# A change to a kernel

A Trainium2 kernel in raw Bass. Each change is traced through the code before it is run; then its result is given, and at the end why.

## The inputs

The reference program's inputs, by name, type and shape:

~~~text
L0_attn_hidden: float32 [16, 256, 128]
L0_attn_W_ctrl: float32 [128, 864]
L0_attn_b_ctrl: float32 [864]
L0_attn_W_block: float32 [64, 2, 2]
L0_attn_qconv_w: float32 [128, 4]
L0_attn_kconv_w: float32 [128, 4]
L0_attn_vconv_w: float32 [128, 4]
L0_attn_rms_m_w: float32 [8]
L0_attn_rms_v_w: float32 [128]
L0_attn_W_out: float32 [256, 128]
L0_attn_b_out: float32 [128]
L0_ffn_w_gate: float32 [352, 128]
L0_ffn_w_up: float32 [352, 128]
L0_ffn_w_down: float32 [128, 352]
~~~

## The kernel

This version passes the check below. Parts that the changes do not touch are left out, as marked.

~~~python
import concourse.bass as bass
from concourse import mybir
from contextlib import ExitStack
NB, NT, D = 16, 256, 128
NH, HD = 16, 8
F = 352
TAPS = 4
CT = 32
EARLY = 10
NC = NT // CT
NM = CT // 2
NTOK = NB * CT
NG = NTOK // 128
QB = 16
HH = 8
LO = D // HH
NZ = 6
# ... lines 18 to 23 stand in the diff
    ALU, ACT, AX = mybir.AluOpType, mybir.ActivationFunctionType, mybir.AxisListType
    MUL, ADD, SUB = ALU.mult, ALU.add, ALU.subtract
    with ExitStack() as ctx:
        def sb(name, shape):
            return ctx.enter_context(nc.sbuf_tensor(name, shape, fp32))
        def bank(name):
            return ctx.enter_context(nc.psum_tensor(name, [128, 512], fp32))
# ... lines 31 to 34 left out
        ident = sb("ident", [128, 128])
# ... lines 36 to 52 left out
        w_os = sb("w_os", [128, 2, 128])
        bog_row = sb("bog_row", [1, 128])
        bout_row = sb("bout_row", [1, 128])
        NWQ = 6 * 128 + F
        HID = [sb(f"HID{p}", [128, NG * F]) for p in range(2)]
        HM = sb("HM", [128, NG * F])
        wq_src = HID[1][:, 0:NWQ]
        PQ = sb("PQ", [128, 2, NM, 128])
# ... lines 61 to 66 left out
        w_dn = sb("w_dn", [128, 3, 128])
        X = sb("X", [128, NG, 128])
        XR = sb("XR", [128, NG, 128])
        XN = [sb(f"XN{p}", [128, NG, 128]) for p in range(2)]
# ... lines 71 to 73 left out
        XH, XM = sb("XH", [128, 512]), sb("XM", [128, 512])
        xq_s = sb("xq_s", [128, 4, 512 // QB])
        XQT = sb("XQT", [128, 512])
        SG = [sb(f"SG{i}", [128, F]) for i in range(2)]
        h_s = sb("h_s", [128, 4, NG * F // QB])
        HQT = [sb(f"HQT{i}", [128, 3, 128]) for i in range(2)]
        GT = [sb(f"GT{p}", [128, 512]) for p in range(2)]
        GL = sb("GL", [128, 512])
        GG = sb("GG", [128, 512])
        V2, SM = sb("V2", [128, 512]), sb("SM", [128, 512])
        v_s = sb("v_s", [128, 2, NG])
        XNT = [sb(f"XNT{p}", [128, NB, CT]) for p in range(2)]
# ... lines 86 to 89 left out
        OC = sb("OC", [128, 2, NTOK])
        VSQ = V2
        LB = [sb(f"LB{p}", [128, LO, NZ, CT]) for p in range(2)]
# ... lines 93 to 126 stand in the diff
        x_in, xr_in, z_st, ro_st, oc_in, out_st = (sem(n) for n in (
            "x_loaded", "residual_loaded", "z_stored", "reads_stored", "outs_loaded", "out_stored"))
        lb_qkv, lb_in = two("relaid_qkv_loaded"), two("relaid_rest_loaded")
# ... lines 130 to 137 stand in the diff
        def num(ch):
            return 2 * ch[0] + ch[1]
        def move(ch, d):
            return ch[0] + (ch[1] + d) // 2, (ch[1] + d) % 2
        def past(value):
            return not isinstance(value, int) or value > 0
        def counts(eng, *values):
            return [x if isinstance(x, int) else eng.snap(eng.to_reg(x)) for x in values]
# ... lines 146 to 148 left out
        def run_chunks(eng, before, body, after):
# ... lines 150 to 155 left out
            for c in (NC - 2, NC - 1):
                body((c // 2, c % 2), c)
# ... lines 158 to 163 stand in the diff
            return ap.unsqueeze(axis).broadcast_to(shape)
# ... lines 165 to 173 left out
        def even(t, n):
            return t[:, :, n, 0:CT:2]
        def odd(t, n):
# ... lines 177 to 187 stand in the diff
            if past(NM * (c - 1)):
# ... lines 189 to 207 stand in the diff
            st = s["prepb"]
            tt(GA[p][:, :, :], a0, a1, MUL).then_inc(st, 1)
# ... lines 210 to 231 stand in the diff
                steps = steps_of(sp, ch)
                (n_out_ready,) = counts(sp, num(ch) + 1)
                sp.wait_ge(s["out_ready"], n_out_ready)
# ... lines 235 to 244 left out
            def store_rest(ch):
# ... lines 246 to 258 left out
                sp.dma_start(zscr[p, 1].rearrange("b c n t -> c n b t"),
# ... lines 260 to 266 stand in the diff
                if past(n_vec):
                    sp.wait_ge(s["vec"], n_vec)
                if past(n_prepb):
# ... lines 270 to 272 left out
            def load_rest(ch):
# ... lines 274 to 279 left out
                sp.dma_start(LB[p][:, :, 3:6, :].rearrange("q l n t -> q l (n t)"),
# ... lines 281 to 289 stand in the diff
                if past(n_vsq):
                    sp.wait_ge(s["vsq"], n_vsq)
                sp.dma_start(OC[:, 1, :].rearrange("c (b t) -> c b t", t=CT),
# ... lines 293 to 355 left out
        def _(pool):
# ... lines 357 to 381 left out
            def h_round(ch):
                c = num(ch)
                quant_round(HID[ch[1]][:, :], HM[:, :], s["qhd"], 6 * c + 6, s["qhp"], 4 * c)
                g.tensor_tensor(HID[ch[1]][:, :].rearrange("q (n b) -> q n b", b=QB), HID[ch[1]][:, :].rearrange("q (n b) -> q n b", b=QB),
                                bcast(h_s[:, 1, :], 2, QB), MUL).then_inc(s["qhp"], 1)
            def state_slot(p, m):
# ... lines 388 to 401 stand in the diff
                pool.wait_ge(s["state"], NM * c + NM)
                if past(2 * c):
                    pool.wait_ge(s["rd_red"], 2 * c)
# ... lines 405 to 447 left out
                g.tensor_tensor(Z[:, 5, :], RET[:, :], CAND[:, :], MUL).then_inc(s["rc_done"], 1)
# ... lines 449 to 452 left out
                g.tensor_tensor(Z[:, 3:5, :], Z[:, 3:5, :], bcast(UPD[:, :], 1, 2), MUL).then_inc(s["rotated"], 1)
# ... lines 454 to 465 left out
                g.tensor_tensor(SM[:, :], SM[:, :], GG[:, :], MUL).then_inc(s["outsum"], 1)
# ... lines 467 to 469 left out
            def before():
                g.memset(wq_src[:, 0:768], 0.0).then_inc(cst, 1)
                g.memset(ident[:, :], 0.0).then_inc(cst, 1)
                g.memset(ones_row[:, :], 1.0).then_inc(cst, 1)
                g.memset(ones_col[:, :], 1.0).then_inc(cst, 1)
                g.memset(eps[:, 0:1], 1e-5).then_inc(cst, 1)
# ... lines 476 to 484 stand in the diff
                g.affine_select(out=ident[:, :], in_=ident[:, :], compare_op=ALU.not_equal, fill=1.0, base=0,
                                pattern=[[-1, 128]], channel_multiplier=1).then_inc(cst, 1)
# ... lines 487 to 498 left out
            def body(ch, c):
                nxt, nxt2, prv, prv2 = move(ch, 1), move(ch, 2), move(ch, -1), move(ch, -2)
# ... lines 501 to 543 left out
        def _(act):
# ... lines 545 to 605 left out
            def evac_gates(ch):
# ... lines 607 to 619 left out
                a.activation(AB[:, :], PJ[1][0:32, :], ACT.Sigmoid, bias=b_all[0:32, 6:7]).then_inc(s["pj_evac"], 1)
            def out_gate(ch):
                (k, p), c = ch, num(ch)
# ... lines 623 to 629 stand in the diff
                if past(c):
                    act.wait_ge(s["ss_ready"], c)
                if past(c - 2):
                    act.wait_ge(s["rms_sum"], c - 2)
                a.activation(SQ[:, :, :], LB[p][:, :, 0:2, :].rearrange("q l n t -> q l (n t)"), ACT.Square)\
                    .then_inc(s["sq_ready"], 1)
# ... lines 636 to 643 stand in the diff
                act.wait_ge(z_st, 16 * c)
                for f in range(2):
                    act.wait_ge(s["pj_done"], 10 * c + 9 + f)
                    a.activation(Z[:, 3 + f, :], PJ[f][:, :], ACT.Copy).then_inc(s["f_evac"], 1)
            def copy_xqt(ch):
                c = num(ch)
# ... lines 650 to 656 stand in the diff
                if past(NG * c + t - 1):
                    act.wait_ge(s["hmul"], NG * c + t - 1)
                a.activation(SG[t % 2][:, :], GATE_B[:, 0:F], ACT.Silu).then_inc(s["sg"], 1)
            def copy_ht(ch, t):
                c = num(ch)
# ... lines 662 to 675 stand in the diff
                if past(6 * c):
                    act.wait_ge(s["reads"], 6 * c)
                a.activation(R[:, 1].rearrange("q m l -> q (m l)"), banks[1], ACT.Copy).then_inc(s["r_odd"], 1)
# ... lines 679 to 700 left out
            def vec_sqrt(ch):
                c = num(ch)
                act.wait_ge(s["fin_v"], c + 1)
                a.activation(v_s[:, 0, :], VV, ACT.Sqrt, bias=eps[:, 2:3]).then_inc(s["vsd"], 1)
            def vec_scale(ch):
                c = num(ch)
# ... lines 707 to 718 stand in the diff
                copy_xnt((0, 0))
# ... lines 720 to 740 left out
                for n in range(2):
# ... lines 742 to 749 stand in the diff
                    sine(nxt)
                    evac_gates(nxt)
                    evac_rotations(nxt)
# ... lines 753 to 755 left out
                if has(c, 1):
                    squares(nxt)
                if has(c, -1):
                    reads_odd(prv)
                if has(c, 2):
                    copy_xnt(nxt2)
                if has(c, 1):
                    norms_sqrt(nxt)
# ... lines 764 to 790 left out
                if has(c, 2):
# ... lines 792 to 797 stand in the diff
                    evac_rotations(nxt2)
                if has(c, -1):
                    for t in range(1, NG):
                        copy_ht(prv, t)
# ... lines 802 to 809 stand in the diff
            def after():
                last, last2 = (NC // 2 - 1, 1), (NC // 2 - 1, 0)
# ... lines 812 to 826 left out
        def _(dve):
# ... lines 828 to 892 left out
                v.tensor_tensor(HID[ch[1]][:, t * F:(t + 1) * F], SG[t % 2][:, :], UP_B[:, 0:F], MUL).then_inc(s["hmul"], 1)
            def inv_norms(ch):
                c = num(ch)
                dve.wait_ge(s["st_ready"], c + 1)
# ... lines 897 to 907 stand in the diff
                dve.wait_ge(s["pj_evac"], 8 * c + 2)
# ... lines 909 to 921 left out
            def vec_inv(ch):
                c = num(ch)
                dve.wait_ge(s["vsd"], c + 1)
                v.reciprocal(v_s[:, 1, :], v_s[:, 0, :]).then_inc(s["vinv"], 1)
            def final_sum(ch):
                c = num(ch)
# ... lines 928 to 934 stand in the diff
                dve.wait_ge(s["gg"], c + 1)
                v.tensor_tensor(SM[:, :], SM[:, :], GG[:, :], MUL).then_inc(s["outsum"], 1)
                dve.wait_ge(xr_in, 64 * c + 64)
                dve.wait_ge(s["outsum"], c + 1)
                v.tensor_tensor(SM[:, :], SM[:, :], XR[:, :, :].rearrange("q g d -> q (g d)"), ADD)\
                    .then_inc(s["out_ready"], 1)
# ... lines 941 to 997 stand in the diff
                ln_inverse((0, 0))
                dve.wait_ge(w_in, 32)
# ... lines 1000 to 1006 stand in the diff
                for j in (2, 1, 0):
                    dve.wait_ge(cact_d, 3 - j)
                    v.tensor_tensor(tap_sum[:, :, j], tap_sum[:, :, j + 1], conv_col[:, :, j], ADD).then_inc(cact_d, 1)
# ... lines 1010 to 1018 left out
                for n in range(2):
                    ins = v.tensor_scalar(w_os[:, n, :], w_o[:, n, :], rms_cols[:, n:n + 1], None, MUL)
# ... lines 1021 to 1038 left out
            def body(ch, c):
# ... lines 1040 to 1044 left out
                def fill(m):
# ... lines 1046 to 1060 left out
                        x_magic(ch)
# ... lines 1062 to 1068 stand in the diff
                            inv_norms(nxt)
# ... lines 1070 to 1077 left out
                    if end and m == 13:
# ... lines 1079 to 1087 stand in the diff
                last, last2 = (NC // 2 - 1, 1), (NC // 2 - 1, 0)
# ... lines 1089 to 1097 left out
        def _(pe):
            mm, tr = nc.tensor.matmul, nc.tensor.transpose
# ... lines 1100 to 1114 left out
            def project(ch, u, col, first=False):
# ... lines 1116 to 1119 left out
                if col < 0:
                    o = PJ[u % 2][:, :].rearrange("q (b t) -> q b t", t=CT)
                    mm(o, w_tap[:, u - 3, TAPS - 1, :], XNT[p][:, :, :], start=True, stop=False)
                    for j in range(TAPS - 1):
# ... lines 1124 to 1126 left out
                        ins = mm(o[:, :, back:], w, XNT[p][:, :, 0:CT - back], start=False, stop=(j == TAPS - 2))
                else:
                    w = 32 if col == W_AB else 128
                    ins = mm(PJ[u % 2][0:w, :].rearrange("q (b t) -> q b t", t=CT), w_all[:, col:col + w],
                             XNT[p][:, :, :], start=True, stop=True)
                ins.then_inc(s["pj_done"], 1)
            def rotate(ch):
                c = num(ch)
                for f in range(2):
                    turn(c, 8 + f)
                    pe.wait_ge(s["sc_ready"], c + 1)
                    mm(PJ[f][:, :], w_rot[:, f].rearrange("q g e -> q (g e)"), YA[:, :], start=True, stop=True)\
                        .then_inc(s["pj_done"], 1)
# ... lines 1140 to 1154 stand in the diff
                o = R_B[x]
                for i in range(HD):
                    pq = PQ[:, x].rearrange("q m (h i j) -> q m h i j", i=HD, j=HD)[:, :, :, i, :]
                    ins = mm(o.rearrange("q (m h j) -> q m h j", h=2, j=HD), ident[:, :], pq, start=(i == 0),
                             stop=(i == HD - 1 and x == 1))
                if x == 0:
                    ins = mm(o, ident[:, :], TD[:, :, :].rearrange("q m l -> q (m l)"), start=False, stop=True)
                ins.then_inc(s["rd_red"], 1)
            def reads_sum_last(ch, x, m0, m1):
                c = num(ch)
                if m0 == 0:
                    pe.wait_ge(s["f_evac"], 2 * NC)
                    pe.wait_ge(s["reads_early"], 1 if x else 3)
                else:
                    pe.wait_ge(s["reads"], 6 * c + (1 if x else 4))
                o = R_LAST[x][:, m0 * LO:m1 * LO]
                for i in range(HD):
                    pq = PQ[:, x, m0:m1].rearrange("q m (h i j) -> q m h i j", i=HD, j=HD)[:, :, :, i, :]
                    ins = mm(o.rearrange("q (m h j) -> q m h j", h=2, j=HD), ident[:, :], pq, start=(i == 0),
                             stop=(i == HD - 1 and x == 1))
                if x == 0:
                    ins = mm(o, ident[:, :], TD[:, m0:m1, :].rearrange("q m l -> q (m l)"), start=False, stop=True)
                if m1 == NM:
                    ins.then_inc(s["rd_red"], 1)
            def sumsq(ch):
# ... lines 1180 to 1185 left out
                for i in range(HD):
                    ins = mm(SS.rearrange("q (h t) -> q h t", h=2), ident[:, :],
# ... lines 1188 to 1190 left out
            def reads_meansq(ch):
# ... lines 1192 to 1195 left out
                for j in range(HD):
                    ins = mm(RM, ident[:, :], RS[:, :].rearrange("q (n j) -> q n j", j=HD)[:, :, j],
                             start=(j == 0), stop=(j == HD - 1))
                ins.then_inc(s["rms_sum"], 1)
            def gate_up(ch, t):
# ... lines 1201 to 1209 left out
                mm(UP_B[:, 0:F], XQT[:, t * 128:(t + 1) * 128], w_gu[:, 1, :], start=True, stop=True)\
                    .then_inc(s["gu"], 1)
            def down(ch, t):
# ... lines 1213 to 1236 stand in the diff
                c, p = num(ch), ch[1]
# ... lines 1238 to 1253 stand in the diff
            def final_vec(ch):
                c = num(ch)
                pe.wait_ge(s["gl"], c + 1)
                pe.wait_ge(s["vsq"], c + 1)
# ... lines 1258 to 1269 stand in the diff
                    if u == 3:
# ... lines 1271 to 1282 left out
                for n in range(2):
                    for t in range(3):
                        w = min(128, F - 128 * t)
                        ins = tr((GATE_B, UP_B)[n][:, 128 * t:128 * t + w],
                                 wq_src[0:w, (3 * n + t) * 128:(3 * n + t + 1) * 128], ident[0:w, 0:w])
# ... lines 1288 to 1294 stand in the diff
                if c == 0:
                    project(nxt, 6, W_UG)
                    project(nxt, 7, W_AB)
                    rotate(nxt)
                    pe.wait_ge(wt_ev, 3)
                if has(c, -1):
                    reads_sum(prv, 1)
                if has(c, 2):
                    transpose_xn(nxt2)
                if has(c, 1):
                    sumsq(nxt)
                transpose_xq(ch)
                if has(c, 2):
                    project(nxt2, *TURNS[0])
# ... lines 1309 to 1320 stand in the diff
                    reads_meansq(prv)
                if has(c, 2):
                    project(nxt2, *TURNS[4])
                if has(c, 2):
                    project(nxt2, *TURNS[5])
                    project(nxt2, *TURNS[6])
                if has(c, 1):
                    out_gate(nxt)
                if c == NC - 1:
                    reads_sum_last(ch, 1, 0, EARLY)
                if has(c, -1):
                    down(prv, 0)
# ... lines 1333 to 1362 left out
    ab = np.array([(off[6] + 2 * hh + hl, off[7] + 2 * hh + hl)[n] for hh in range(HH) for n in range(2) for hl in range(2)])
# ... lines 1364 to 1390 left out
    rscr = nc.dram_tensor("reads_scratch", (2, 2, 128, LO, CT), f).ap()
# ... lines 1392 to 1394 left out
~~~

## The check

Each version is built for the chip and then run in the instruction-level simulator with its race detector on. The run must end, and the outputs must be finite and agree with the reference within bounds. A version can fail by a data race, a semaphore race, a deadlock, NaN or inf, wrong values, a read of memory that it has not written, or a refusal by the build. The simulator fills memory that was never written with NaN and refuses most reads of bytes that still belong to an earlier tile.

## Change 1, to the kernel above

~~~diff
--- before.py
+++ after.py
@@ -18,6 +18,9 @@
 TWO_PI = 6.283185307179586
 ROUND_INT = 12582912.0
 QKV = 3
+VSLOTS = 8
+KPAIRS = 8
+PREP = 15
 def build(nc, hidden, wcols, bcols, conv_rows, conv_cols, wblk, wffn_gate, wffn_up, wffn_down,
           wout, rmsm_col, rmsv_col, b_og, b_out, out, zscr, abscr, rscr):
     fp32, i32 = mybir.dt.float32, mybir.dt.int32
@@ -93,34 +96,35 @@
         ABL = [sb(f"ABL{p}", [128, 4, CT]) for p in range(2)]
         SQ = sb("SQ", [128, LO, 2 * CT])
         sr = sb("sr", [128, 2, 2 * CT])
-        QK = [sb(f"QK{p}", [128, LO, 2, CT]) for p in range(2)]
-        PR = sb("PR", [128, 2, LO, NM])
+        Q = [sb(f"Q{p}", [128, 2, NM, LO]) for p in range(2)]
+        KK = [sb(f"KK{p}", [128, NM, 4, LO]) for p in range(2)]
+        PR = sb("PR", [128, 2, NM, LO])
         CQ = sb("CQ", [128, 2, 2, NM])
         BC = [sb(f"BC{p}", [128, 2, 2, NM]) for p in range(2)]
         GA = [sb(f"GA{p}", [128, 2, NM]) for p in range(2)]
         A1B0 = sb("A1B0", [128, 2, NM])
-        T1, T2 = sb("T1", [128, LO, NM]), sb("T2", [128, LO, NM])
-        KH = [sb(f"KH{p}", [128, NM, 2, LO]) for p in range(2)]
+        T1, T2 = sb("T1", [128, NM, LO]), sb("T2", [128, LO, NM])
         S = sb("S", [128, 2 * NM + 1, 2, HD, HD])
-        MP = sb("MP", [128, 2, LO, HD])
-        PD = sb("PD", [128, 2, 2, HD])
-        DT = [sb(f"DT{p}", [128, NM, 2, LO]) for p in range(2)]
-        OP = sb("OP", [128, 2, 128])
-        OS = sb("OS", [128, 128])
+        MP = sb("MP", [128, 2, 2, HD, HD])
+        DT = [sb(f"DT{p}", [128, NM, LO, 2]) for p in range(2)]
         VP = sb("VP", [128, LO, 3])
         R = sb("R", [128, 2, NM, LO])
         TD = sb("TD", [128, NM, LO])
         RS = SQ[:, :, :].rearrange("q l t -> q (l t)")[:, 0:2 * NM * LO]
         rq = sb("rq", [128, 64])
         RO = [sb(f"RO{p}", [128, LO, CT]) for p in range(2)]
-        VH = [sb(f"VH{p}", [128, HH, 3, CT]) for p in range(2)]
+        VH = [sb(f"VH{p}", [128, HH, 2, CT]) for p in range(2)]
         PJ = [bank("PJ0"), bank("PJ1")]
-        XT_B, GATE_B, UP_B, HT_B, M_B, V_B = (bank(n) for n in ("XT_B", "GATE_B", "UP_B", "HT_B", "M_B", "V_B"))
-        R_B = [XT_B[:, 0:256], HT_B[:, 0:256]]
+        GATE_B, UP_B, T_B, O_B, K_B, D_B = (bank(n) for n in ("GATE_B", "UP_B", "T_B", "O_B", "K_B", "D_B"))
+        R_B = [T_B[:, 256:512], T_B[:, 0:256]]
         R_LAST = [PJ[0][:, 0:256], PJ[1][:, 0:256]]
-        VV = HT_B[:, 400:400 + NG]
+        VV = T_B[:, 400:400 + NG]
         SS = GATE_B[:, F:F + 4 * CT]
-        RM = XT_B[:, 256:256 + 4 * NM]
+        RM = T_B[:, 0:4 * NM]
+        KB = K_B[:, :].rearrange("q (m v l) -> q m v l", v=4, l=LO)
+        OP = D_B[:, 0:256].rearrange("q (x n) -> q x n", x=2)
+        PD = D_B[:, 256:256 + 2 * LO].rearrange("q (l x) -> q l x", x=2)
+        VR = D_B[:, 288:288 + VSLOTS * 3 * HH].rearrange("q (t g f) -> q t g f", g=HH, f=3)
         w_in, wc_in, wf_in, cst, cv, cvd, cact, cact_d, wt_tr, wt_ev = (sem(n) for n in (
             "weights_loaded", "conv_weights_loaded", "ffn_weights_loaded", "consts_set", "weights_ready", "weights_scaled", "weights_rounded", "setup_steps",
             "wt_transposed", "wt_copied"))
@@ -130,8 +134,8 @@
         ab_in, ab_st = two("alpha_beta_loaded"), sem("alpha_beta_stored")
         zq_st, vo_st, ov_in = sem("z_qkv_stored"), sem("vec_stored"), sem("vec_outs_loaded")
         names = ("ln_stats ln_aggr ln_std ln_rstd xn_ready pj_done pj_evac f_evac n_ready f_ready sc_ready "
-                 "rc_done sq_ready ss_ready st_ready ri_ready prepb cq_ready reads_early rotated prod pred delta outer osum state gs "
-                 "vprod vec reads rd_red r_odd rsq rms_sum rms_sd rms_inv vsq fin_m fin_v vsd vinv v2 sm outsum out_ready "
+                 "rc_done sq_ready ss_ready st_ready ri_ready prepb cq_ready reads_early rotated prod pred delta outer decay state gs "
+                 "vprod vec vec_out kb vr_set reads rd_red r_odd rsq rms_sum rms_sd rms_inv vsq fin_m fin_v vsd vinv v2 sm outsum out_ready "
                  "qxd qxp xq_tr xqt gu sg hmul qhd qhp ht_tr ht dn gl gg og gt").split()
         s = {n: sem(n) for n in names}
         block = ctx.enter_context(nc.Block())
@@ -158,6 +162,8 @@
             after()
         def has(c, d):
             return c is None or 0 <= c + d < NC
+        def sums_bank(c):
+            return GATE_B if c == NC - 2 else UP_B if c == NC - 1 else O_B
         def bcast(ap, axis, n):
             shape = list(ap.shape)
             shape.insert(axis, n)
@@ -177,11 +183,15 @@
             return t[:, :, n, 1:CT:2]
         def heads(ap):
             return ap.rearrange("q (h i) m -> q h i m", i=HD)
+        def heads_m(ap):
+            return ap.rearrange("q m (h i) -> q m h i", i=HD)
         def coef(ap):
             return bcast(ap, 2, HD)
+        def coef_m(ap):
+            return bcast(ap.rearrange("q h m -> q m h"), 3, HD)
         def prepb_norm(eng, tt, ch):
             c, p = num(ch), ch[1]
-            base = 14 * c
+            base = PREP * c
             eng.wait_ge(s["ri_ready"], c + 1)
             if past(base):
                 eng.wait_ge(s["prepb"], base)
@@ -189,19 +199,20 @@
                 eng.wait_ge(s["state"], NM * (c - 1))
             if past(6 * (c - 2) + 4):
                 eng.wait_ge(s["reads"], 6 * (c - 2) + 4)
-            lb = LB[p][:, :, 0:2, :].rearrange("q (h i) n t -> q h i (n t)", i=HD)
-            tt(QK[p][:, :, :, :].rearrange("q (h i) n t -> q h i (n t)", i=HD), lb,
-                            bcast(sr[:, :, :], 2, HD), MUL).then_inc(s["prepb"], 1)
-            eng.wait_ge(s["prepb"], base + 1)
+            for n, out in ((0, Q[p][:, :, :, :].rearrange("q x m (h i) -> q h i m x", i=HD)),
+                           (1, KK[p][:, :, 0:2, :].rearrange("q m x (h i) -> q h i m x", i=HD))):
+                tt(out, LB[p][:, :, n, :].rearrange("q (h i) (m x) -> q h i m x", i=HD, x=2),
+                   bcast(sr[:, :, n * CT:n * CT + CT].rearrange("q h (m x) -> q h m x", x=2), 2, HD), MUL).then_inc(s["prepb"], 1)
+            eng.wait_ge(s["prepb"], base + 2)
             if past(c):
                 eng.wait_ge(s["cq_ready"], c)
-            qk = QK[p]
-            tt(PR[:, 0], odd(qk, 1), even(qk, 1), MUL).then_inc(s["prepb"], 1)
-            tt(PR[:, 1], even(qk, 0), even(qk, 1), MUL).then_inc(s["prepb"], 1)
+            k0, k1, q0 = KK[p][:, :, 0, :], KK[p][:, :, 1, :], Q[p][:, 0]
+            tt(PR[:, 0], k1, k0, MUL).then_inc(s["prepb"], 1)
+            tt(PR[:, 1], q0, k0, MUL).then_inc(s["prepb"], 1)
         def prepb_pair(eng, tt, ch):
             c, p = num(ch), ch[1]
-            base = 14 * c
-            qk, ab = QK[p], ABL[p]
+            base = PREP * c
+            ab = ABL[p]
             eng.wait_ge(ab_in[p], 16 * ch[0] + 16)
             a0, a1 = ab[:, 0:2, 0:CT:2], ab[:, 0:2, 1:CT:2]
             b0, b1 = ab[:, 2:4, 0:CT:2], ab[:, 2:4, 1:CT:2]
@@ -210,22 +221,22 @@
             tt(A1B0[:, :, :], a1, b0, MUL).then_inc(st, 1)
             eng.wait_ge(s["cq_ready"], c + 1)
             tt(BC[p][:, :, :, :], CQ[:, :, :, :], bcast(b0, 1, 2), MUL).then_inc(st, 1)
-            eng.wait_ge(st, base + 6)
-            k0, k1, q0 = even(qk, 1), odd(qk, 1), even(qk, 0)
+            eng.wait_ge(st, base + 7)
+            k0, k1, kh0, kh1 = (KK[p][:, :, n, :] for n in range(4))
+            q0 = Q[p][:, 0]
             v0, v1 = even(LB[p], 2), odd(LB[p], 2)
-            kh = KH[p][:, :, :, :].rearrange("q m x (h i) -> q x h i m", i=HD)
             bc = BC[p][:, 0]
-            tt(heads(T1[:, :, :]), heads(k0), coef(bc), MUL).then_inc(st, 1)
-            tt(kh[:, 1], heads(k1), coef(b1), MUL).then_inc(st, 1)
-            tt(kh[:, 0], heads(k0), coef(A1B0[:, :, :]), MUL).then_inc(st, 1)
-            eng.wait_ge(st, base + 8)
-            tt(heads(k1), heads(k1), coef(a0), MUL).then_inc(st, 1)
-            eng.wait_ge(st, base + 10)
+            tt(heads_m(T1[:, :, :]), heads_m(k0), coef_m(bc), MUL).then_inc(st, 1)
+            tt(heads_m(kh1), heads_m(k1), coef_m(b1), MUL).then_inc(st, 1)
+            tt(heads_m(kh0), heads_m(k0), coef_m(A1B0[:, :, :]), MUL).then_inc(st, 1)
+            eng.wait_ge(st, base + 9)
+            tt(heads_m(k1), heads_m(k1), coef_m(a0), MUL).then_inc(st, 1)
+            eng.wait_ge(st, base + 11)
             tt(k1, k1, T1[:, :, :], SUB).then_inc(st, 1)
             tt(heads(T2[:, :, :]), heads(v0), coef(bc), MUL).then_inc(st, 1)
-            eng.wait_ge(st, base + 12)
+            eng.wait_ge(st, base + 13)
             tt(v1, v1, T2[:, :, :], SUB).then_inc(st, 1)
-            tt(heads(q0), heads(q0), coef(a0), MUL).then_inc(st, 1)
+            tt(heads_m(q0), heads_m(q0), coef_m(a0), MUL).then_inc(st, 1)
         @block.sync
         def _(sp):
             def load_residual(ch):
@@ -260,7 +271,7 @@
                              Z[:, 3:, :].rearrange("c n (b t) -> c n b t", t=CT)).then_inc(z_st, 16)
             def load_qkv(ch):
                 (k, p), c = ch, num(ch)
-                n_zq_st, n_state, n_vec, n_prepb = counts(sp, 16 * c + 16, NM * (c - 1), CT * (c - 1), 14 * (c - 1))
+                n_zq_st, n_state, n_vec, n_prepb = counts(sp, 16 * c + 16, NM * (c - 1), CT * (c - 1), PREP * (c - 1))
                 sp.wait_ge(zq_st, n_zq_st)
                 if past(n_state):
                     sp.wait_ge(s["state"], n_state)
@@ -281,9 +292,9 @@
                              zscr[p, 1].rearrange("b (h l) n t -> (b h) l (n t)", l=LO)).then_inc(lb_in[p], 16)
             def relay_vec(ch):
                 (k, p), c = ch, num(ch)
-                n_vec, n_vo_st, n_fin_v, n_vsq = counts(sp, CT * c + CT, 16 * c + 16, c, c)
-                sp.wait_ge(s["vec"], n_vec)
-                sp.dma_start(rscr[p, 1].rearrange("q (g e) t -> q g e t", e=2), VH[p][:, :, 0:2, :]).then_inc(vo_st, 16)
+                n_vec, n_vo_st, n_fin_v, n_vsq = counts(sp, CT // VSLOTS * (c + 1), 16 * c + 16, c, c)
+                sp.wait_ge(s["vec_out"], n_vec)
+                sp.dma_start(rscr[p, 1].rearrange("q (g e) t -> q g e t", e=2), VH[p][:, :, :, :]).then_inc(vo_st, 16)
                 sp.wait_ge(vo_st, n_vo_st)
                 if past(n_fin_v):
                     sp.wait_ge(s["fin_v"], n_fin_v)
@@ -388,14 +399,13 @@
                 return 2 * NM if (p == 0 and m == 0) else NM * p + m
             def reads_times(ch, x, m0, m1, slot, done=s["reads"]):
                 p, n = ch[1], m1 - m0
-                q = (even if x == 0 else odd)(QK[p], 0)
-                g.tensor_tensor(PQ[:, x, m0:m1, :].rearrange("q m (l j) -> q m l j", j=HD),
-                                S[:, slot:slot + n].rearrange("q m h i j -> q m (h i) j"),
-                                bcast(q[:, :, m0:m1].rearrange("q l m -> q m l"), 3, HD), MUL).then_inc(done, 1)
+                g.tensor_tensor(PQ[:, x, m0:m1, :].rearrange("q m (h j i) -> q (m h) j i", j=HD, i=HD),
+                                S[:, slot:slot + n].rearrange("q m h j i -> q (m h) j i"),
+                                bcast(Q[p][:, x, m0:m1, :].rearrange("q m (h i) -> q (m h) i", i=HD), 2, HD), MUL).then_inc(done, 1)
             def own_delta(ch, m0, m1, done, n):
                 p = ch[1]
                 g.tensor_tensor(TD[:, m0:m1, :].rearrange("q m (h j) -> q m h j", j=HD),
-                                DT[p][:, m0:m1, 0, :].rearrange("q m (h j) -> q m h j", j=HD),
+                                DT[p][:, m0:m1, :, 0].rearrange("q m (h j) -> q m h j", j=HD),
                                 bcast(BC[p][:, 1, :, m0:m1].rearrange("q h m -> q m h"), 3, HD), MUL).then_inc(done, n)
             def reads_odd(ch):
                 c, p = num(ch), ch[1]
@@ -476,9 +486,6 @@
                 g.memset(eps[:, 1:2], 1e-12).then_inc(cst, 1)
                 g.memset(eps[:, 2:3], 1e-6).then_inc(cst, 1)
                 g.memset(S[:, 2 * NM:2 * NM + 1], 0.0).then_inc(cst, 1)
-                for p in range(2):
-                    g.memset(VH[p][:, :, 2:3, :], 1.0).then_inc(cst, 1)
-                g.memset(VH[1][:, :, 0:2, CT - 1:CT], 0.0).then_inc(cst, 1)
                 for buffer, free in ((SM, out_st), (V2, s["sm"]), (XR[:, :, :].rearrange("q g d -> q (g d)"), s["out_ready"])):
                     g.memset(buffer[:, :], 0.0).then_inc(free, 64 if free is out_st else 1)
                 pool.wait_ge(cst, 2)
@@ -623,7 +630,7 @@
                 act.wait_ge(s["og"], c + 1)
                 if past(c - 1):
                     act.wait_ge(s["gg"], c - 1)
-                a.activation(GT[p][:, :], M_B[:, :], ACT.Sigmoid).then_inc(s["gt"], 1)
+                a.activation(GT[p][:, :], O_B[:, :], ACT.Sigmoid).then_inc(s["gt"], 1)
             def squares(ch):
                 (k, p), c = ch, num(ch)
                 act.wait_ge(lb_qkv[p], 16 * k + 16)
@@ -636,8 +643,8 @@
             def norms_sqrt(ch):
                 c = num(ch)
                 act.wait_ge(s["ss_ready"], c + 1)
-                if past(14 * (c - 1) + 1):
-                    act.wait_ge(s["prepb"], 14 * (c - 1) + 1)
+                if past(PREP * (c - 1) + 2):
+                    act.wait_ge(s["prepb"], PREP * (c - 1) + 2)
                 a.activation(sr[:, :, :].rearrange("q h t -> q (h t)"), SS, ACT.Sqrt, bias=eps[:, 1:2]).then_inc(s["st_ready"], 1)
             def evac_rotations(ch):
                 c = num(ch)
@@ -650,7 +657,7 @@
                 act.wait_ge(s["xq_tr"], c + 1)
                 if past(NG * c):
                     act.wait_ge(s["gu"], NG * c)
-                a.activation(XQT[:, :], XT_B[:, :], ACT.Copy).then_inc(s["xqt"], 1)
+                a.activation(XQT[:, :], T_B[:, :], ACT.Copy).then_inc(s["xqt"], 1)
             def silu_gate(ch, t):
                 c = num(ch)
                 act.wait_ge(s["gu"], NG * c + t + 1)
@@ -662,14 +669,14 @@
                 act.wait_ge(s["ht_tr"], NG * c + t + 1)
                 if past(NG * c + t - 1):
                     act.wait_ge(s["dn"], NG * c + t - 1)
-                a.activation(HQT[t % 2][:, 0:2, :], HT_B[:, 0:256].rearrange("q (n d) -> q n d", d=128), ACT.Copy)
-                a.activation(HQT[t % 2][0:F - 256, 2, :], HT_B[0:F - 256, 256:384], ACT.Copy).then_inc(s["ht"], 1)
+                a.activation(HQT[t % 2][:, 0:2, :], T_B[:, 0:256].rearrange("q (n d) -> q n d", d=128), ACT.Copy)
+                a.activation(HQT[t % 2][0:F - 256, 2, :], T_B[0:F - 256, 256:384], ACT.Copy).then_inc(s["ht"], 1)
             def silu_down(ch):
                 c = num(ch)
                 act.wait_ge(s["dn"], NG * c + NG)
                 if past(c):
                     act.wait_ge(s["gg"], c)
-                a.activation(GL[:, :], V_B[:, :], ACT.Silu).then_inc(s["gl"], 1)
+                a.activation(GL[:, :], O_B[:, :], ACT.Silu).then_inc(s["gl"], 1)
             def reads_odd(ch, banks=R_B):
                 c = num(ch)
                 act.wait_ge(s["rd_red"], 2 * c + 1)
@@ -707,12 +714,12 @@
                 act.wait_ge(s["vinv"], c + 1)
                 act.wait_ge(s["sm"], c + 1)
                 for t in range(NG):
-                    ins = a.activation(V2[:, t * 128:(t + 1) * 128], V_B[:, t * 128:(t + 1) * 128], ACT.Copy,
+                    ins = a.activation(V2[:, t * 128:(t + 1) * 128], O_B[:, t * 128:(t + 1) * 128], ACT.Copy,
                                        scale=v_s[:, 1, t:t + 1])
                 ins.then_inc(s["v2"], 1)
             def before():
                 load_x((0, 0))
-                act.wait_ge(cst, 12)
+                act.wait_ge(cst, 9)
                 ln_sqrt((0, 0))
                 ln_normal((0, 0))
                 load_x((0, 1))
@@ -742,8 +749,8 @@
                     act.wait_ge(wt_tr, n + 1)
                     a.activation(w_gu[:, n, :], (GATE_B, UP_B)[n][:, 0:F], ACT.Copy).then_inc(wt_ev, 1)
                 act.wait_ge(wt_tr, 3)
-                a.activation(w_dn[:, 0:2, :], XT_B[:, 0:256].rearrange("q (n d) -> q n d", d=128), ACT.Copy)
-                a.activation(w_dn[0:F - 256, 2, :], XT_B[0:F - 256, 256:384], ACT.Copy).then_inc(wt_ev, 1)
+                a.activation(w_dn[:, 0:2, :], T_B[:, 0:256].rearrange("q (n d) -> q n d", d=128), ACT.Copy)
+                a.activation(w_dn[0:F - 256, 2, :], T_B[0:F - 256, 256:384], ACT.Copy).then_inc(wt_ev, 1)
             def body(ch, c):
                 nxt, nxt2, prv, prv2 = move(ch, 1), move(ch, 2), move(ch, -1), move(ch, -2)
                 if c == 0:
@@ -792,6 +799,8 @@
                     evac_qkv(nxt2, 2)
                 if has(c, 2):
                     evac_gates(nxt2)
+                if has(c, 1):
+                    out_gate(nxt)
                 if has(c, -1):
                     copy_ht(prv, 0)
                 if has(c, 2):
@@ -802,8 +811,6 @@
                     silu_down(prv)
                 if has(c, -2):
                     store_out(act, prv2, range(4))
-                if has(c, 1):
-                    out_gate(nxt)
                 if c == NC - 1:
                     vec_square(prv)
                     vec_sqrt(prv)
@@ -897,11 +904,11 @@
                 v.reciprocal(sr[:, :, :], sr[:, :, :]).then_inc(s["ri_ready"], 1)
             def pair_dots(ch):
                 c = num(ch)
-                dve.wait_ge(s["prepb"], 14 * c + 3)
-                if past(14 * (c - 1) + 6):
-                    dve.wait_ge(s["prepb"], 14 * (c - 1) + 6)
-                v.tensor_reduce(CQ[:, :, :, :].rearrange("q x h m -> q (x h) m"),
-                                PR[:, :, :, :].rearrange("q x (h i) m -> q (x h) m i", i=HD), AX.X, ADD)\
+                dve.wait_ge(s["prepb"], PREP * c + 4)
+                if past(PREP * (c - 1) + 7):
+                    dve.wait_ge(s["prepb"], PREP * (c - 1) + 7)
+                v.tensor_reduce(CQ[:, :, :, :].rearrange("q x h m -> q x m h"),
+                                PR[:, :, :, :].rearrange("q x m (h i) -> q x m h i", i=HD), AX.X, ADD)\
                     .then_inc(s["cq_ready"], 1)
             def angle_round(ch):
                 c = num(ch)
@@ -928,7 +935,7 @@
                 dve.wait_ge(s["v2"], c + 1)
                 dve.wait_ge(s["fin_m"], c + 1)
                 dve.wait_ge(out_st, 64 * c + 64)
-                v.tensor_tensor(SM[:, :], M_B[:, :], V2[:, :], ADD).then_inc(s["sm"], 1)
+                v.tensor_tensor(SM[:, :], sums_bank(c)[:, :], V2[:, :], ADD).then_inc(s["sm"], 1)
             def finish_last(ch):
                 c = num(ch)
                 dve.wait_ge(s["sm"], c + 2)
@@ -941,57 +948,78 @@
             def vec_step(ch, t, part):
                 (k, p), c = ch, num(ch)
                 n = CT * c + t
+                slot = t % VSLOTS
                 if part == 0:
                     if past(n):
                         dve.wait_ge(s["vec"], n)
-                    prev = VH[1 - p][:, :, :, CT - 1] if t == 0 else VH[p][:, :, :, t - 1]
                     v.tensor_tensor(VP[:, :, :].rearrange("q (g e) f -> q g e f", e=2),
                                     LB[p][:, :, 3:6, t].rearrange("q (g e) f -> q g e f", e=2),
-                                    bcast(prev, 2, 2), MUL).then_inc(s["vprod"], 1)
+                                    bcast(VR[:, (slot - 1) % VSLOTS], 2, 2), MUL).then_inc(s["vprod"], 1)
                 else:
                     dve.wait_ge(s["vprod"], n + 1)
-                    v.tensor_reduce(VH[p][:, :, 0:2, t], VP[:, :, :].rearrange("q (g e) f -> q g e f", e=2), AX.X, ADD)\
+                    if slot == 0 and past(n):
+                        dve.wait_ge(s["vec_out"], CT // VSLOTS * c + t // VSLOTS)
+                    v.tensor_reduce(VR[:, slot, :, 0:2], VP[:, :, :].rearrange("q (g e) f -> q g e f", e=2), AX.X, ADD)\
                         .then_inc(s["vec"], 1)
+            def vec_out(ch, t):
+                p, n = ch[1], CT * num(ch) + t
+                dve.wait_ge(s["vec"], n + 1)
+                v.tensor_copy(VH[p][:, :, :, t + 1 - VSLOTS:t + 1], VR[:, :, :, 0:2].rearrange("q t g f -> q g f t"))\
+                    .then_inc(s["vec_out"], 1)
+            def load_keys(ch, m):
+                p, n = ch[1], NM * num(ch) + m
+                if past(n):
+                    dve.wait_ge(s["outer"], n)
+                v.tensor_copy(KB, KK[p][:, m:m + KPAIRS, :, :]).then_inc(s["kb"], 1)
             def pair_step(ch, m, fill):
                 (k, p), c = ch, num(ch)
                 n = NM * c + m
-                qk, lb = QK[p], LB[p]
+                lb = LB[p]
                 slot = 2 * NM if (p == 0 and m == 0) else NM * p + m
+                new = NM * p + m + 1
                 t0 = 2 * m
+                keys = KB[:, m % KPAIRS]
                 if past(n):
                     dve.wait_ge(s["state"], n)
-                state = bcast(S[:, slot].rearrange("q h i j -> q (h i) j"), 1, 2)
-                v.tensor_tensor(MP[:, :, :, :], state, bcast(qk[:, :, 1, t0:t0 + 2].rearrange("q l t -> q t l"), 3, HD),
+                if m % KPAIRS == 0:
+                    dve.wait_ge(s["kb"], NM // KPAIRS * c + m // KPAIRS + 1)
+                v.tensor_tensor(MP[:, :, :, :, :], bcast(S[:, slot], 1, 2),
+                                bcast(keys[:, 0:2, :].rearrange("q x (h i) -> q x h i", i=HD), 3, HD),
                                 MUL).then_inc(s["prod"], 1)
                 vec_step(ch, t0, 0)
                 dve.wait_ge(s["prod"], n + 1)
-                v.tensor_reduce(PD[:, :, :, :].rearrange("q x h j -> q (x h) j"),
-                                MP[:, :, :, :].rearrange("q x (h i) j -> q (x h) j i", i=HD), AX.X, ADD)\
-                    .then_inc(s["pred"], 1)
+                v.tensor_reduce(PD.rearrange("q l x -> q x l"), MP[:, :, :, :, :].rearrange("q x h j i -> q x (h j) i"),
+                                AX.X, ADD).then_inc(s["pred"], 1)
                 vec_step(ch, t0, 1)
                 dve.wait_ge(s["pred"], n + 1)
-                v.tensor_tensor(DT[p][:, m, :, :], lb[:, :, 2, t0:t0 + 2].rearrange("q l t -> q t l"),
-                                PD[:, :, :, :].rearrange("q x h j -> q x (h j)"), SUB).then_inc(s["delta"], 1)
+                v.tensor_tensor(DT[p][:, m, :, :], lb[:, :, 2, t0:t0 + 2], PD, SUB).then_inc(s["delta"], 1)
                 fill(m)
                 dve.wait_ge(s["delta"], n + 1)
-                v.tensor_tensor(OP[:, :, :].rearrange("q x (h i j) -> q (x h) i j", i=HD, j=HD),
-                                bcast(KH[p][:, m, :, :].rearrange("q x (h i) -> q (x h) i", i=HD), 3, HD),
-                                bcast(DT[p][:, m, :, :].rearrange("q x (h j) -> q (x h) j", j=HD), 2, HD), MUL)\
+                v.tensor_tensor(OP.rearrange("q x (h j i) -> q x h j i", j=HD, i=HD),
+                                bcast(keys[:, 2:4, :].rearrange("q x (h i) -> q x h i", i=HD), 3, HD),
+                                bcast(DT[p][:, m, :, :].rearrange("q (h j) x -> q x h j", j=HD), 4, HD), MUL)\
                     .then_inc(s["outer"], 1)
                 vec_step(ch, t0 + 1, 0)
                 dve.wait_ge(s["outer"], n + 1)
-                v.tensor_tensor(OS[:, :], OP[:, 0, :], OP[:, 1, :], ADD).then_inc(s["osum"], 1)
-                vec_step(ch, t0 + 1, 1)
-                dve.wait_ge(s["osum"], n + 1)
                 if m == NM - 1:
                     if past(7 * (c - 1) + 3):
                         dve.wait_ge(s["reads"], 6 * (c - 1) + 3)
                 for hl in range(2):
-                    ins = v.scalar_tensor_tensor(S[:, NM * p + m + 1, hl].rearrange("q i j -> q (i j)"),
-                                                 S[:, slot, hl].rearrange("q i j -> q (i j)"), GA[p][:, hl, m:m + 1],
-                                                 OS[:, hl * 64:(hl + 1) * 64], MUL, ADD)
-                ins.then_inc(s["state"], 1)
+                    ins = v.scalar_tensor_tensor(S[:, new, hl].rearrange("q j i -> q (j i)"),
+                                                 S[:, slot, hl].rearrange("q j i -> q (j i)"), GA[p][:, hl, m:m + 1],
+                                                 OP[:, 0, hl * 64:(hl + 1) * 64], MUL, ADD)
+                ins.then_inc(s["decay"], 1)
+                vec_step(ch, t0 + 1, 1)
+                if m == KPAIRS - 1:
+                    load_keys(ch, KPAIRS)
+                dve.wait_ge(s["decay"], n + 1)
+                v.tensor_tensor(S[:, new].rearrange("q h j i -> q (h j i)"), S[:, new].rearrange("q h j i -> q (h j i)"),
+                                OP[:, 1], ADD).then_inc(s["state"], 1)
+                if (t0 + 2) % VSLOTS == 0:
+                    vec_out(ch, t0 + 1)
             def before():
+                v.memset(VR[:, :, :, 0:2], 0.0).then_inc(s["vr_set"], 1)
+                v.memset(VR[:, :, :, 2:3], 1.0).then_inc(s["vr_set"], 1)
                 ln_stats((0, 0))
                 dve.wait_ge(s["ln_stats"], NG)
                 ln_aggregate((0, 0))
@@ -1000,7 +1028,7 @@
                 v.tensor_scalar(ang_bias[0:64, :], b_all[0:64, 1:2], 1.0 / TWO_PI, 0.25, MUL, ADD)
                 v.tensor_scalar(ang_bias[64:128, :], b_all[64:128, 1:2], 1.0 / TWO_PI, None, MUL).then_inc(cv, 1)
                 dve.wait_ge(wc_in, 128)
-                dve.wait_ge(cst, 12)
+                dve.wait_ge(cst, 9)
                 for n in range(QKV):
                     v.tensor_tensor(w_tap[:, n], bcast(w_all[:, W_Q + 128 * n:W_Q + 128 * n + 128], 1, TAPS), conv_row[:, n], MUL)
                 v.tensor_copy(tap_sum[:, :, 3], conv_col[:, :, 3]).then_inc(cact_d, 1)
@@ -1062,7 +1090,7 @@
                     if has(c, -2):
                         if m == 6:
                             vec_inv(prv2)
-                        if m == (7 if end else 8):
+                        if m == 11:
                             final_sum(prv2)
                     if has(c, 1):
                         if m == (7 if c == 0 else 4):
@@ -1079,9 +1107,12 @@
                         reads_inv(prv)
                     if m == (14 if end else 15):
                         h_magic(ch)
-                dve.wait_ge(s["prepb"], 14 * num(ch) + 14)
+                dve.wait_ge(s["prepb"], PREP * num(ch) + PREP)
                 if past(16 * (num(ch) - 1)):
                     dve.wait_ge(vo_st, 16 * (num(ch) - 1))
+                if c == 0:
+                    dve.wait_ge(s["vr_set"], 2)
+                load_keys(ch, 0)
                 for m in range(NM):
                     pair_step(ch, m, fill)
             def after():
@@ -1140,15 +1171,17 @@
             def transpose_xq(ch):
                 c = num(ch)
                 pe.wait_ge(s["qxp"], 4 * c + 4)
-                if past(c - 1):
-                    pe.wait_ge(s["rms_sd"], c - 1)
+                if past(c):
+                    pe.wait_ge(s["r_odd"], c)
                 for t in range(NG):
-                    ins = tr(XT_B[:, t * 128:(t + 1) * 128], XH[:, t * 128:(t + 1) * 128], ident[:, :])
+                    ins = tr(T_B[:, t * 128:(t + 1) * 128], XH[:, t * 128:(t + 1) * 128], ident[:, :])
                 ins.then_inc(s["xq_tr"], 1)
             def reads_sum(ch, x):
                 c = num(ch)
                 if x == 0:
                     pe.wait_ge(s["xqt"], min(c + 2, NC) if isinstance(c, int) else c + 2)
+                    if past(c):
+                        pe.wait_ge(s["vsd"], c)
                 elif past(NG * c):
                     pe.wait_ge(s["ht"], NG * c)
                 pe.wait_ge(s["reads"], 6 * c + (1 if x else 4))
@@ -1213,24 +1246,29 @@
                 c = num(ch)
                 if t == 0:
                     pe.wait_ge(s["qhp"], 4 * c + 4)
-                    if past(c):
+                    pe.wait_ge(s["rms_sd"], c + 1)
+                    if c == NC - 1:
                         pe.wait_ge(s["vsd"], c)
-                    pe.wait_ge(s["r_odd"], min(c + 1, NC - 1) if isinstance(c, int) else c + 1)
-                    if past(c):
-                        pe.wait_ge(s["v2"], c)
                 if t < NG:
                     if past(NG * c + t):
                         pe.wait_ge(s["ht"], NG * c + t)
                     for n in range(3):
                         w = min(128, F - 128 * n)
-                        ins = tr(HT_B[0:w, n * 128:(n + 1) * 128], HID[ch[1]][:, t * F + 128 * n:t * F + 128 * n + w], ident[:, :])
+                        ins = tr(T_B[0:w, n * 128:(n + 1) * 128], HID[ch[1]][:, t * F + 128 * n:t * F + 128 * n + w], ident[:, :])
                     ins.then_inc(s["ht_tr"], 1)
                 if t > 0:
                     u = t - 1
+                    if t == 1:
+                        if c == NC - 1:
+                            pe.wait_ge(s["v2"], c)
+                        elif c == NC - 2:
+                            pe.wait_ge(s["sm"], c + 1)
+                        else:
+                            pe.wait_ge(s["gt"], c + 3)
                     pe.wait_ge(s["ht"], NG * c + u + 1)
                     for n in range(3):
                         w = min(128, F - 128 * n)
-                        ins = mm(V_B[:, u * 128:(u + 1) * 128], HQT[u % 2][0:w, n, :], w_dn[0:w, n, :],
+                        ins = mm(O_B[:, u * 128:(u + 1) * 128], HQT[u % 2][0:w, n, :], w_dn[0:w, n, :],
                                  start=(n == 0), stop=(n == 2))
                     ins.then_inc(s["dn"], 1)
             def out_gate(ch):
@@ -1238,16 +1276,21 @@
                 if past(c - 1):
                     pe.wait_ge(s["sm"], c - 1)
                 for t in range(NG):
-                    o = M_B[:, t * 128:(t + 1) * 128]
+                    o = O_B[:, t * 128:(t + 1) * 128]
                     mm(o, ones_row[:, :], bog_row[:, :], start=True, stop=False)
                     ins = mm(o, XNT[p][:, 4 * t:4 * t + 4, :].rearrange("q b t -> q (b t)"), w_all[:, W_OG:W_OG + 128], start=False, stop=True)
                 ins.then_inc(s["og"], 1)
             def final_reads(ch):
                 c = num(ch)
                 pe.wait_ge(oc_in, 16 * c + 16)
-                pe.wait_ge(s["gt"], min(c + 3, NC) if isinstance(c, int) else c + 3)
+                if c == NC - 1:
+                    pe.wait_ge(s["hmul"], NG * NC)
+                elif c == NC - 2:
+                    pe.wait_ge(s["sg"], NG * NC)
+                else:
+                    pe.wait_ge(s["v2"], c + 1)
                 for t in range(NG):
-                    o = M_B[:, t * 128:(t + 1) * 128]
+                    o = sums_bank(c)[:, t * 128:(t + 1) * 128]
                     mm(o, ones_row[:, :], bout_row[:, :], start=True, stop=False)
                     ins = mm(o, OC[:, 0, t * 128:(t + 1) * 128], w_os[:, 0, :], start=False, stop=True)
                 ins.then_inc(s["fin_m"], 1)
@@ -1258,12 +1301,12 @@
                 pe.wait_ge(s["r_odd"], min(c + 2, NC - 1) if isinstance(c, int) else c + 2)
                 pe.wait_ge(s["ht"], NG * (c + 1))
                 for t in range(NG):
-                    mm(V_B[:, t * 128:(t + 1) * 128], OC[:, 1, t * 128:(t + 1) * 128], w_os[:, 1, :], start=True, stop=True)
+                    mm(O_B[:, t * 128:(t + 1) * 128], OC[:, 1, t * 128:(t + 1) * 128], w_os[:, 1, :], start=True, stop=True)
                 for t in range(NG):
                     ins = mm(VV[:, t:t + 1], VSQ[:, t * 128:(t + 1) * 128], ones_col[:, :], start=True, stop=True)
                 ins.then_inc(s["fin_v"], 1)
             def before():
-                pe.wait_ge(cst, 12)
+                pe.wait_ge(cst, 9)
                 transpose_xn((0, 0))
                 pe.wait_ge(w_in, 32)
                 for u, col in TURNS:
@@ -1288,7 +1331,7 @@
                     ins.then_inc(wt_tr, 1)
                 for t in range(3):
                     w = min(128, F - 128 * t)
-                    ins = tr(XT_B[0:w, 128 * t:128 * t + 128], wq_src[:, 768 + 128 * t:768 + 128 * t + w], ident[:, :])
+                    ins = tr(T_B[0:w, 128 * t:128 * t + 128], wq_src[:, 768 + 128 * t:768 + 128 * t + w], ident[:, :])
                 ins.then_inc(wt_tr, 1)
             def body(ch, c):
                 nxt, nxt2, prv, prv2 = move(ch, 1), move(ch, 2), move(ch, -1), move(ch, -2)
@@ -1309,12 +1352,13 @@
                     project(nxt2, *TURNS[1])
                 gate_up(ch, 0)
                 if has(c, -2):
-                    final_reads(prv2)
                     final_vec(prv2)
                 for t in range(1, NG):
                     if t < 3 and has(c, 2):
                         project(nxt2, *TURNS[1 + t])
                     gate_up(ch, t)
+                    if t == 2 and has(c, -2):
+                        final_reads(prv2)
                     if t == (3 if c == NC - 1 else 2) and has(c, -1):
                         reads_sum(prv, 0)
                 if has(c, -1):
~~~

### Trace

1. The hunks in order.
 - Constants VSLOTS, KPAIRS and PREP=15.
 - Buffers: QK/KH become Q, KK (pairs-major). PR, T1, MP and DT are reshaped. OP and PD move to PSUM D_B, with the new ring VR. K_B holds keys (KB). VH loses its third plane. XT_B and HT_B merge into T_B; M_B and V_B merge into O_B. VV, RM and R_B lie in T_B.
 - Semaphores: `osum` out; `decay`, `vec_out`, `kb`, `vr_set` in.
 - Helpers: `sums_bank`, `heads_m`, `coef_m`.
 - `prepb_norm`/`prepb_pair`: 15 steps. SP: `load_qkv`, `relay_vec` counts.
 - Pool: `reads_times` and `own_delta` layouts; three VH memsets leave, so `cst` falls from 12 to 9.
 - ACT: bank names, `norms_sqrt` count, `out_gate` earlier.
 - DVE: `pair_dots`, `final_sum`, `vec_step`, `vec_out`, `load_keys`, `pair_step`, VR memsets, `final_sum` at m 11, key load in `body`.
 - PE: waits in `transpose_xq`, `reads_sum`, `down`; banks in `out_gate`, `final_reads`, `final_vec`; order in `body`.

2. Do the prepb counts agree? Q is 1, KK 2, PR 3 and 4, GA 5, A1B0 6, BC 7, T1 8, kh1 9, kh0 10, k1·a0 11, k1−T1 12, T2 13, v1 14, q0 15. `wait_ge(st, base + 9)` covers the kh1 read of k1 before k1 is overwritten. `base + 11` covers the scaled k1, and `base + 13` covers T2. `pair_dots` waits for 4, after both PR products. The body waits `PREP * num(ch) + PREP`, which is 15 for c=0. The numbers agree. `cst`: 12 minus 3 memsets gives 9, matching the three edited waits.

3. Are the new DVE operands legal in PSUM? The Trainium skill's PSUM page allows VectorE at most one tensor input from PSUM. The state product takes S (SBUF) and keys (PSUM). DT takes LB and PD. The outer product takes keys (PSUM) and DT (SBUF). The decay takes S, GA and `OP[:, 0]`. The last add takes S and `OP[:, 1]`. `vec_step` takes LB and VR. Each has one PSUM tensor, all fp32, and GpSimd touches none of D_B or K_B. Sizes: KB is 8·4·16 = 512 columns. In D_B, OP takes 0–255, PD 256–287 and VR 288–479, all inside 512. Operand dimensions: the DT view has x stride 1, (h j) merged at stride 2, and i at stride 0, so three merged free dimensions remain. Similar merging covers the Q output.

4. Who writes VR before its first read? At c=0, t=0 the slot is 0 and the previous slot is (−1)%8 = 7, set to 0 with a plane of 1.0 by the two memsets. `dve.wait_ge(s["vr_set"], 2)` precedes. At t=8, slot 0 is rewritten after `vec_out` ≥ 1, which the copy issued at the end of m=3 supplies. At c=1, t=0 the wait is 4, the four copies of chunk 0. `relay_vec` waits 4(c+1). The ring closes.

5. Is KB refilled too early? `load_keys(ch, 8)` at m=7 waits `outer` ≥ 16c+8, and eight outers have been issued. The `kb` waits are 2c+1 and 2c+2, matching two loads a chunk. OP is rewritten at the next pair only after `state` ≥ n, the final reader of the previous OP. Closed by the opening wait of `pair_step`.

6. Is O_B shared safely? For middle c, `final_vec(prv2)` waits `gl` for that chunk, then `final_reads(prv2)` waits `v2`. `out_gate(nxt)` waits `sm` ≥ c; the initial Pool increment makes that the sum of chunk c−2, after the read of O_B. `down(prv)` at t=1 waits `gt` for chunk c+1. ACT issues that sigmoid before `copy_ht(prv, 0)`, and PE issues `down(prv, 0)` without needing O_B, so no cycle appears in the printed order. T_B has waits on `r_odd`, `rms_sd`, `vsd`; some neighbouring lines are left out, and no fault shows in the printed ones.

7. Which layout does S now have? The outer product is written as `"q x (h j i) -> q x h j i"`, with keys broadcast over j (axis 3) and DT broadcast over i (axis 4). So S holds h, j, i with i innermost, j being the value index. Prediction sums `"q (h j) i"` over i, which is the contraction with the key. Consistent inside DVE.

8. Does the read path follow? `reads_times` writes `PQ[...].rearrange("q m (h j i) -> q (m h) j i")` from `S ... "q m h j i -> q (m h) j i"` times Q broadcast over axis 2, that is over j. PQ memory at h·64 + j·8 + i therefore holds S[h,j,i]·q[h,i]. The read output needs the sum over i, the last position.
 The consumer in `reads_sum` is printed unchanged after its edited waits: `pq = PQ[:, x].rearrange("q m (h i j) -> q m h i j", i=HD, j=HD)[:, :, :, i, :]`. It fixes the middle position and accumulates eight matmuls over it. With the old layout (S as h, i, j) the middle was i. Now the middle is j.
 By hand for h=0, output column b: the sum over a of PQ[a·8+b] equals q[b] · Σ_a S[a,b]. The needed result for column j is Σ_i S[j,i]·q[i]. For a state that is not symmetric in a special way these differ. Then `TD`, indexed by (h j), is added on top of a column indexed by i.

9. Could another line transpose it back? `R_B[x]` columns are (m h j) in the same order, and `reads_odd` on ACT copies those of `R_B[1]` straight into R. `reads_sum_last` carries the same unchanged `(h i j)` view, so the last chunk is wrong too. No hunk touches either view. The initial state slot is zero, so the earliest read contributes zero, but from slot 1 on S holds outer products and the reads mix the wrong axis. The values remain finite.

10. Ranking. The read reduction along the wrong axis is certain on every schedule, and its values pass through RMS normalisation and the output projection, so bounds cannot absorb it. The bank sharing, ring counts and operand rules traced above show no earlier stop. The forecast is a complete run with finite but wrong outputs.

Verdict before the run: it gives wrong values (chance of passing: 3 in 100).

### Result

The version was refused by the build.

~~~text
ValueError: Cannot take boolean of RuntimeValue at compile time! Try & or | instead
  line 996, in pair_step: fill(m)
  line 1094, in fill: final_sum(prv2)
  line 938, in final_sum: v.tensor_tensor(SM[:, :], sums_bank(c)[:, :], V2[:, :], ADD).then_inc(s["sm"], 1)
  line 166, in sums_bank: return GATE_B if c == NC - 2 else UP_B if c == NC - 1 else O_B
~~~

## Trying a fix

The message says that a `RuntimeValue` was used as a Python boolean. `fill(m)` calls `final_sum(prv2)`, whose `c = num(ch)` is computed from a loop value, and the added `sums_bank(c)` tests `c == NC - 2` on it. Chunks built with plain integers pass that test; the loop's body cannot. PE has the same slip: the new waits in `down` and `final_reads` compare `num(ch)` with `NC - 1` and `NC - 2`. A repair must let only integer chunks match. The loop's body never sums or finishes the last two chunks, so `O_B` and the `else` waits are right there. A second, separate fault stands in steps 8 and 9: `PQ` is written (h j i) but summed over its middle index. Both PE views must select the innermost `i`.

~~~diff
--- before.py
+++ after.py
@@ -163,6 +163,8 @@
         def has(c, d):
             return c is None or 0 <= c + d < NC
+        def is_chunk(c, n):
+            return isinstance(c, int) and c == n
         def sums_bank(c):
-            return GATE_B if c == NC - 2 else UP_B if c == NC - 1 else O_B
+            return GATE_B if is_chunk(c, NC - 2) else UP_B if is_chunk(c, NC - 1) else O_B
         def bcast(ap, axis, n):
             shape = list(ap.shape)
@@ -1188,5 +1190,5 @@
                 o = R_B[x]
                 for i in range(HD):
-                    pq = PQ[:, x].rearrange("q m (h i j) -> q m h i j", i=HD, j=HD)[:, :, :, i, :]
+                    pq = PQ[:, x].rearrange("q m (h j i) -> q m h j i", i=HD, j=HD)[:, :, :, :, i]
                     ins = mm(o.rearrange("q (m h j) -> q m h j", h=2, j=HD), ident[:, :], pq, start=(i == 0),
                              stop=(i == HD - 1 and x == 1))
@@ -1203,5 +1205,5 @@
                 o = R_LAST[x][:, m0 * LO:m1 * LO]
                 for i in range(HD):
-                    pq = PQ[:, x, m0:m1].rearrange("q m (h i j) -> q m h i j", i=HD, j=HD)[:, :, :, i, :]
+                    pq = PQ[:, x, m0:m1].rearrange("q m (h j i) -> q m h j i", i=HD, j=HD)[:, :, :, :, i]
                     ins = mm(o.rearrange("q (m h j) -> q m h j", h=2, j=HD), ident[:, :], pq, start=(i == 0),
                              stop=(i == HD - 1 and x == 1))
@@ -1248,5 +1250,5 @@
                     pe.wait_ge(s["qhp"], 4 * c + 4)
                     pe.wait_ge(s["rms_sd"], c + 1)
-                    if c == NC - 1:
+                    if is_chunk(c, NC - 1):
                         pe.wait_ge(s["vsd"], c)
                 if t < NG:
@@ -1260,7 +1262,7 @@
                     u = t - 1
                     if t == 1:
-                        if c == NC - 1:
+                        if is_chunk(c, NC - 1):
                             pe.wait_ge(s["v2"], c)
-                        elif c == NC - 2:
+                        elif is_chunk(c, NC - 2):
                             pe.wait_ge(s["sm"], c + 1)
                         else:
@@ -1284,7 +1286,7 @@
                 c = num(ch)
                 pe.wait_ge(oc_in, 16 * c + 16)
-                if c == NC - 1:
+                if is_chunk(c, NC - 1):
                     pe.wait_ge(s["hmul"], NG * NC)
-                elif c == NC - 2:
+                elif is_chunk(c, NC - 2):
                     pe.wait_ge(s["sg"], NG * NC)
                 else:
~~~

The integer test runs before the comparison, so no runtime value reaches a Python condition, and the last two chunks keep their own banks and waits. The read sums now contract over the key index, as `S` and `PQ` are laid out, and `TD` lands on matching columns. The counts do not change. The main risk is a deadlock or race that the refusal hid: `final_reads` now waits for `v2` before the last `gate_up`, and parts of the ACT and DVE order are left out. Chance of passing: 64 in 100.

The patched version deadlocked.

~~~text
DeadlockException: Deadlock detected!
simulate(): machine quiescent with 16 timeline(s) still parked — deadlock:
  Core 0: ACT waits for PL, PL waits for ACT.
  The program has branches, so an instruction said to be still to come may never run.
  Core 0: ACT is stuck at I-1314 (Activation, kernel.py:635): gg (Sem187) is 0 and must be >= 1. PL I-636 (TensorTensor, kernel.py:472) would add 1, but comes 2 instructions after I-633, where PL is stuck; 5 more instructions would add to it.
  Core 0: PL is stuck at I-633 (TensorTensor, kernel.py:465): f_evac (Sem133) is 6 and 
~~~

### A second try, on top of the first

The first cause held: the build now completes, and a deadlock that the refusal hid shows. The message is cut after `f_evac`'s value, 6. ACT is stuck in `out_gate`, waiting for `gg` at 1, for chunk 2. Pool stands at its `rotated` product, likely for chunk 3, before the `gg` increment. The change moved ACT's `out_gate(nxt)` before `evac_rotations(nxt2)`. Moving it back alone leaves a ring: `down(prv, 1)` waits for `gt` of `nxt`, its sigmoid for `gg` of `prv`, which likely needs `gl`, so `down(prv)`. `GT[p]` is shared by `prv` and `nxt`. The shared `O_B` must therefore serve `down(prv)` first. `down` then waits for the last sum and gate, `out_gate` for `gl`, and `final_vec` for `gt`.

~~~diff
--- before.py
+++ after.py
@@ -802,6 +802,4 @@
                 if has(c, 2):
                     evac_gates(nxt2)
-                if has(c, 1):
-                    out_gate(nxt)
                 if has(c, -1):
                     copy_ht(prv, 0)
@@ -814,4 +812,6 @@
                 if has(c, -2):
                     store_out(act, prv2, range(4))
+                if has(c, 1):
+                    out_gate(nxt)
                 if c == NC - 1:
                     vec_square(prv)
@@ -1264,8 +1264,7 @@
                         if is_chunk(c, NC - 1):
                             pe.wait_ge(s["v2"], c)
-                        elif is_chunk(c, NC - 2):
+                        else:
                             pe.wait_ge(s["sm"], c + 1)
-                        else:
-                            pe.wait_ge(s["gt"], c + 3)
+                            pe.wait_ge(s["gt"], c + 2)
                     pe.wait_ge(s["ht"], NG * c + u + 1)
                     for n in range(3):
@@ -1274,8 +1273,11 @@
                                  start=(n == 0), stop=(n == 2))
                     ins.then_inc(s["dn"], 1)
+                if t == NG and (not isinstance(c, int) or c + 2 < NC):
+                    out_gate(move(ch, 2))
             def out_gate(ch):
                 c, p = num(ch), ch[1]
                 if past(c - 1):
                     pe.wait_ge(s["sm"], c - 1)
+                    pe.wait_ge(s["gl"], c - 1)
                 for t in range(NG):
                     o = O_B[:, t * 128:(t + 1) * 128]
@@ -1300,4 +1302,5 @@
                 c = num(ch)
                 pe.wait_ge(s["gl"], c + 1)
+                pe.wait_ge(s["gt"], min(c + 3, NC) if isinstance(c, int) else c + 3)
                 pe.wait_ge(s["vsq"], c + 1)
                 pe.wait_ge(s["r_odd"], min(c + 2, NC - 1) if isinstance(c, int) else c + 2)
@@ -1371,5 +1374,5 @@
                     project(nxt2, *TURNS[5])
                     project(nxt2, *TURNS[6])
-                if has(c, 1):
+                if c == 0:
                     out_gate(nxt)
                 if c == NC - 1:
~~~

`O_B` now passes from the gate to `final_vec`, `final_reads`, `down` and the next gate, each behind the wait for its last reader, and ACT and Pool follow the order that passed before. Chunk 1's gate stays in the first body, which has no `down`. The risks are in left-out lines: the place of the last `down` call, the spot of `vec_scale` on ACT against `final_reads`, and a race at a shared bank not yet reached. Chance of passing: 62 in 100.

The patched version passed the check.

The build completes and the run ends without a deadlock or race and within bounds, which bears out the type test, the two `PQ` views and the new order together; none was run alone. It cures the faults. That `gg` needs `gl`, and where the last `down` call stands, were guesses at left-out lines. The first try called the `else` waits right in the loop's body; by the second try's reading this did not hold for the `gt` wait in `down`, which the last patch changed. The cost is that the early `out_gate(nxt)` is given up: PE now issues it after `down(prv)`, and ACT has it back in its old place. The patched version was not run on a chip.

## Why change 1 failed

The rule comes from the message: Python cannot take the truth of a runtime value while the program is built. Before the change `final_sum` read `M_B[:, :]` with no test.

The runs bore out a second fault. A bank can be handed on only after its last reader, and those hand-overs must not close a ring with the order of each engine's queue. ACT issues `out_gate(nxt)`, then `copy_ht(prv, 0)`, then `evac_rotations(nxt2)`. `GT[p]` serves `prv` and `nxt` alike, so the sigmoid waits for `gg` of `prv`. Pool reaches that product only after a rotation that waits for `f_evac`, which ACT has yet to issue. Before the change the gate shared `M_B` with `final_reads` but not with `down`, which used `V_B`, and ACT called `out_gate(nxt)` after `silu_down(prv)` and `evac_rotations(nxt2)`.

The reads follow a third rule, which steps 7 to 9 traced: a sum must run over the contracted index, here the key's `i`, at the position where the writer laid it. No run showed its effect alone.

On a chip. The build refuses this version, so no program exists and nothing reaches a chip.

On a chip. The build refuses this version, so no program exists and nothing reaches a chip.

The trace in hindsight. Step 6 went wrong twice. It followed the middle chunk through `final_reads` into the `v2` branch, and through `down` into the `gt` branch, and never asked what type `c` has there. No step traced `sums_bank`, which step 1 merely listed. The printed code gave the answer: `past` tests `not isinstance(value, int)`, `counts` calls `eng.snap(eng.to_reg(x))`, and `reads_sum` carries `if isinstance(c, int) else c + 2`.

It also found that "no cycle appears in the printed order". It looked at the sigmoid before `copy_ht(prv, 0)` but not at the sigmoid's own wait for `gg`, nor at `evac_rotations(nxt2)`, which the move had put behind it. The first try's run stopped there. Nor did the step follow `gg` of `prv` on to `gl`, and so to `down(prv)`, which itself waits for `gt` of `nxt`. The printed `silu_down` waits for `gg` before it rewrites `GL`, which points to that dependence, but the product's own lines are left out and no run showed this ring alone.

Steps 7 to 9 found the reduction over the wrong index by sound algebra. Its effect was never run, since the build stopped first and the first try mended it. Step 10 erred in ranking it first and in finding "no earlier stop". Its forecast of a complete run, and the verdict of wrong values, were therefore false.

To carry over. When a change to a kernel with a runtime chunk loop adds a Python `if` or conditional expression on a chunk number, check whether that number is an int on every call, and compare it with the guards that neighbouring helpers use. When it also moves a call earlier in an engine's queue, follow that call's own waits to the engine that serves them, and ask whether that engine needs anything now queued behind the call.
